# A change to a kernel

A Trainium2 kernel in Tile for eight cores. Each change is traced through the code before it is run; then its result is given, and at the end why.

## The inputs

From the reference program:

~~~python
kernel_name = 'mk_seq_postln_d1_jaxref_r8_e3c83c'
~~~

The reference program's inputs, by name, type and shape, before any split over the cores:

~~~text
L0_attn_hidden_states: bfloat16 [8, 512, 256]
L0_attn_W_qkvz: bfloat16 [256, 12288]
L0_attn_W_ba: bfloat16 [256, 64]
L0_attn_conv_weight: bfloat16 [8192, 4]
L0_attn_A_log: bfloat16 [32]
L0_attn_dt_bias: bfloat16 [32]
L0_attn_norm_weight: bfloat16 [128]
L0_attn_W_out: bfloat16 [4096, 256]
L0_ffn_W_up: bfloat16 [1024, 256]
L0_ffn_W_gate: bfloat16 [1024, 256]
L0_ffn_W_down: bfloat16 [256, 1024]
~~~

## The kernel

This version passes the check below.

~~~python
import concourse.bass as bass
import concourse.tile as tile
from concourse import mybir
BF = mybir.dt.bfloat16
F32 = mybir.dt.float32
ALU = mybir.AluOpType
AF = mybir.ActivationFunctionType
AX = mybir.AxisListType
NK, NV, D, S, C = 16, 32, 128, 512, 4
KHG = 2
NG = NK // KHG
HG = 2 * KHG
def input_shard_spec():
    return {"L0_attn_hidden_states": (("core_a", "core_b", "hbm"), None, None)}
def bc(ap, axis, n):
    a = ap.unsqueeze(axis)
    shp = list(a.shape)
    shp[axis] = n
    return a.to_broadcast(shp)
def kernel(tc, ins, outs):
    nc = tc.nc
    V, A, G, PE, SP = nc.vector, nc.scalar, nc.gpsimd, nc.tensor, nc.sync
    x_d = ins["L0_attn_hidden_states"]
    wq_d = ins["L0_attn_W_qkvz"]
    wba_d = ins["L0_attn_W_ba"]
    cw_d = ins["L0_attn_conv_weight"]
    al_d = ins["L0_attn_A_log"]
    dtb_d = ins["L0_attn_dt_bias"]
    nw_d = ins["L0_attn_norm_weight"]
    wo_d = ins["L0_attn_W_out"]
    wu_d, wg_d, wd_d = ins["L0_ffn_W_up"], ins["L0_ffn_W_gate"], ins["L0_ffn_W_down"]
    out = outs[0]
    from contextlib import ExitStack
    with ExitStack() as es:
        cst = es.enter_context(tc.tile_pool(name="cst", bufs=1))
        wrk = es.enter_context(tc.tile_pool(name="wrk", bufs=2))
        grp = es.enter_context(tc.tile_pool(name="grp", bufs=2))
        dr = es.enter_context(tc.tile_pool(name="dr", bufs=1, space=bass.MemoryType.DRAM))
        pp = es.enter_context(tc.tile_pool(name="pp", bufs=2, space=bass.MemoryType.PSUM))
        def ps(tag, dt=F32, n=512):
            if tag in "AB":
                tag = "F"
            return pp.tile([128, n], dt, tag=tag, name="ps" + tag, bufs={"F": 4, "I": 2, "S": 2}[tag])
        chain = [None]
        def ordered(i):
            if chain[0] is not None:
                tc.add_manual_dep(i.ins, chain[0].ins.name,
                                  mybir.DependencyInfo(mybir.DependencyClass.NoSync, mybir.DependencyReason.DATA),
                                  reason="act table order")
            chain[0] = i
            return i
        def after(i, j):
            if j is not None:
                tc.add_manual_dep(i.ins, j.ins.name,
                                  mybir.DependencyInfo(mybir.DependencyClass.NoSync, mybir.DependencyReason.DATA),
                                  reason="engine order")
            return i
        xtok = grp.tile([128, C, 256], BF, tag="og", name="xtok", bufs=3)
        SP.dma_start(xtok[:], x_d[0].rearrange("(c p) d -> p c d", p=128))
        wba = cst.tile([128, 2, 64], BF, name="wba")
        SP.dma_start(wba[:], wba_d.rearrange("(k p) n -> p k n", p=128))
        cwn = wrk.tile([64, 512], BF, tag="sq", name="cwn", bufs=4)
        SP.dma_start(cwn[:], cw_d.rearrange("(n p) j -> n (p j)", p=128))
        alog = cst.tile([32, 1], BF, name="alog")
        SP.dma_start(alog[:], al_d.rearrange("(h o) -> h o", o=1))
        dtb = cst.tile([32, 1], BF, name="dtb")
        SP.dma_start(dtb[:], dtb_d.rearrange("(h o) -> h o", o=1))
        nw = cst.tile([128, 1], BF, name="nw")
        SP.dma_start(nw[:], nw_d.rearrange("(h o) -> h o", o=1))
        wq_v = wq_d.rearrange("(k p) (h n) -> p k h n", p=128, h=NK)
        wo_v = wo_d.rearrange("(h p) n -> p h n", p=128)
        identf = cst.tile([128, 128], F32, name="identf")
        ident = cst.tile([128, 128], BF, name="ident")
        G.memset(identf[:], 1.0)
        G.affine_select(identf[:], identf[:], pattern=[[1, 128]], compare_op=ALU.is_equal,
                        fill=0.0, base=0, channel_multiplier=-1)
        V.tensor_copy(ident[:], identf[:])
        i32f = cst.tile([128, 32], F32, name="i32f")
        V.tensor_add(i32f[:], identf[:, 0:32], identf[:, 32:64])
        V.tensor_add(i32f[:], i32f[:], identf[:, 64:96])
        V.tensor_add(i32f[:], i32f[:], identf[:, 96:128])
        i32c = cst.tile([128, 32], BF, name="i32c")
        V.tensor_copy(i32c[:], i32f[:])
        eps6 = cst.tile([128, 1], F32, name="eps6")
        V.memset(eps6[:], 1e-6)
        eps5 = cst.tile([128, 1], F32, name="eps5")
        V.memset(eps5[:], 1e-5)
        mhalf = cst.tile([128, 2], F32, name="mhalf")
        V.memset(mhalf[:], -0.5)
        onesf = cst.tile([128, 128], F32, name="onesf")
        V.memset(onesf[:], 1.0)
        one1 = cst.tile([128, 1], F32, name="one1")
        V.memset(one1[:], 1.0)
        selq = cst.tile([128, 2, HG], BF, name="selq")
        V.memset(selq[:], 0.0)
        for kl in range(KHG):
            V.memset(selq[:, kl, 2 * kl:2 * kl + 2], 1.0)
        onesb = cst.tile([128, 128], BF, name="onesb")
        V.memset(onesb[:], 1.0)
        sel1 = cst.tile([128, 16], BF, name="sel1")
        V.memset(sel1[:], 0.0)
        V.memset(sel1[:, 8:9], 1.0)
        msk = cst.tile([128, 5, 32], BF, name="msk")
        blk = cst.tile([128, 6, 32], F32, name="blk")
        for li in range(6):
            b = 1 << li
            nb = 128 // b
            full = wrk.tile([128, 128], F32, tag="mfull", name="mfull")
            V.memset(full[:], 1.0)
            G.affine_select(full[:], full[:], pattern=[[-b, nb], [0, b]], compare_op=ALU.is_ge,
                            fill=0.0, base=0, channel_multiplier=1)
            G.affine_select(full[:], full[:], pattern=[[b, nb], [0, b]], compare_op=ALU.is_ge,
                            fill=0.0, base=b - 1, channel_multiplier=-1)
            V.tensor_add(blk[:, li, :], full[:, 0:32], full[:, 32:64])
            V.tensor_add(blk[:, li, :], blk[:, li, :], full[:, 64:96])
            V.tensor_add(blk[:, li, :], blk[:, li, :], full[:, 96:128])
        lowf = wrk.tile([128, 128], F32, tag="mfull", name="lowf")
        V.memset(lowf[:], 1.0)
        G.affine_select(lowf[:], lowf[:], pattern=[[-1, 128]], compare_op=ALU.is_ge,
                        fill=0.0, base=-1, channel_multiplier=1)
        low = cst.tile([128, 32], F32, name="low")
        for q in range(4):
            V.tensor_copy(low[32 * q:32 * q + 32, :], lowf[32 * q:32 * q + 32, 32 * q:32 * q + 32])
        for li in range(5):
            m0 = wrk.tile([128, 32], F32, tag="m0", name="m0")
            V.tensor_sub(m0[:], blk[:, li + 1, :], blk[:, li, :])
            V.tensor_mul(m0[:], m0[:], low[:])
            V.tensor_sub(msk[:, li, :], i32f[:], m0[:])
        cmask = cst.tile([128, C, 128], BF, name="cmask")
        V.memset(cmask[:], 0.0)
        G.affine_select(cmask[:], cmask[:], pattern=[[0, C], [1, 128]], compare_op=ALU.is_ge,
                        fill=-1e30, base=0, channel_multiplier=-1)
        Ls, Rs = [], []
        for i in range(2):
            L = cst.tile([128, S], BF, name="L%d" % i)
            R = cst.tile([128, S], BF, name="R%d" % i)
            V.memset(L[:], 1.0)
            V.memset(R[:], 1.0)
            Ls.append(L)
            Rs.append(R)
        xT = cst.tile([128, 2, S], BF, name="xT")
        for k in range(2):
            p = ps("B", BF)
            for c in range(C):
                PE.transpose(p[:, 128 * c:128 * c + 128], xtok[:, c, 128 * k:128 * k + 128], ident[:])
            V.tensor_copy(xT[:, k, :], p[:])
        cw = cst.tile([128, 64, 4], F32, name="cw")
        p = ps("B", BF)
        for j in range(4):
            PE.transpose(p[:, 64 * j:64 * j + 64], cwn[:, j:512:4], ident[0:64, 0:64])
        V.tensor_copy(cw[:].rearrange("p n j -> p j n"), p[:, 0:256].rearrange("p (j n) -> p j n", j=4))
        def project(w):
            p = ps("A")
            for k in range(2):
                PE.matmul(p[:], lhsT=w[:, k, :], rhs=xT[:, k, :], start=(k == 0), stop=(k == 1))
            return p
        npre = [0]
        def pre_tile(p):
            pre = wrk.tile([128, S + 4], BF, tag="pre", name="pre", bufs=3)
            G.memset(pre[:, 0:3], 0.0)
            if True:
                A.activation(pre[:, 3:3 + S], p[:], AF.Copy)
            else:
                V.tensor_copy(pre[:, 3:3 + S], p[:])
            npre[0] += 1
            return pre
        def diags(n):
            dg = wrk.tile([128, 4, 128], BF, tag="dg", name="dg", bufs=3)
            G.affine_select(dg[:], bc(cw[:, n, :], 2, 128), pattern=[[0, 4], [1, 128]], compare_op=ALU.is_equal,
                            fill=0.0, base=0, channel_multiplier=-1)
            return dg
        nwf = cst.tile([128, 1], F32, name="nwf")
        V.tensor_copy(nwf[:], nw[:])
        dtbf = cst.tile([32, 1], F32, name="dtbf")
        negA = cst.tile([32, 1], F32, name="negA")
        wbr = cst.tile([128, 2, 2, NK, 2], BF, name="wbr")
        onesr = cst.tile([32, 128], F32, name="onesr")
        GLBh = cst.tile([128, NV, C], F32, name="GLBh")
        GLB = GLBh[:].rearrange("p h c -> p c h")
        sS = cst.tile([128, C, NV], F32, name="sS")
        ktS = cst.tile([128, C, NV], F32, name="ktS")
        gdec = cst.tile([128, C, NV], F32, name="gdec")
        gl_d = dr.tile([32, C], F32, name="gl_d")
        hml_d = dr.tile([NV, 2, 3, S], BF, name="hml_d")
        eq_d = dr.tile([NV, S], BF, name="eq_d")
        mark = {"qkvz": None}
        def gates():
            V.tensor_copy(dtbf[:], dtb[:])
            ordered(A.activation(negA[:], alog[:], AF.Exp))
            V.tensor_scalar(negA[:], negA[:], -1.0, None, ALU.mult)
            for w in range(2):
                V.tensor_copy(wbr[:, :, w, :, :],
                              wba[:].rearrange("p k (h w) -> p k h w", w=4)[:, :, :, 2 * w:2 * w + 2])
            wbf = wbr[:].rearrange("p k w h r -> p k w (h r)")
            pa, pb = ps("S"), ps("S")
            for w, p_ in ((1, pa), (0, pb)):
                for k in range(2):
                    PE.matmul(p_[0:32, :], lhsT=wbf[:, k, w, :], rhs=xT[:, k, :], start=(k == 0), stop=(k == 1))
            ez = [grp.tile([128, 2, S], F32, tag="PA", name="e%d" % i, bufs=3) for i in range(2)]
            ab = ez[0][0:32, :, :]
            sp = ez[1][0:32, :, :]
            qq = grp.tile([128, S], F32, tag="ktok", name="qq")
            Q = qq[0:64, :]
            Gc = Q[0:32, :]
            V.tensor_scalar(ab[:, 0, :], pa[0:32, :], dtbf[:], None, ALU.add)
            V.tensor_scalar(ab[:, 1, :], pb[0:32, :], -1.0, None, ALU.mult)
            ordered(A.activation(sp, ab, AF.Abs))
            ordered(A.activation(sp, sp, AF.Exp, scale=-1.0))
            ordered(A.activation(sp, sp, AF.Ln, bias=one1[0:32, :]))
            V.scalar_tensor_tensor(sp, ab, 0.0, sp, ALU.max, ALU.add)
            tcc = sp[:, 0, :]
            V.tensor_scalar(tcc, tcc, negA[:], None, ALU.mult)
            V.memset(onesr[:], 1.0)
            for c in range(C):
                V.tensor_tensor_scan(Gc[:, 128 * c:128 * c + 128], onesr[:], tcc[:, 128 * c:128 * c + 128],
                                     0.0, ALU.mult, ALU.add)
            SP.dma_start(gl_d[:], Gc.rearrange("h (c t) -> h c t", c=C)[:, :, 127])
            SP.dma_start(GLBh[:], gl_d[:].unsqueeze(0).to_broadcast([128, NV, C]))
            V.scalar_tensor_tensor(Q[32:64, :], Gc, -1.0, sp[:, 1, :], ALU.mult, ALU.subtract)
            hml = grp.tile([64, 3, S], BF, tag="og", name="hml", bufs=3)
            rem = wrk.tile([64, S], F32, tag="rl", name="rem", bufs=1)[:]
            V.tensor_copy(hml[:, 0, :], Q)
            V.tensor_sub(rem, Q, hml[:, 0, :])
            V.tensor_copy(hml[:, 1, :], rem)
            V.tensor_sub(rem, rem, hml[:, 1, :])
            mark["hml"] = V.tensor_copy(hml[:, 2, :], rem)
            for q in range(2):
                SP.dma_start(hml_d[:, q], hml[32 * q:32 * q + 32, :, :])
            return Q
        def gates_b(Q):
            Gc = Q[0:32, :]
            eqs = wrk.tile([32, S], BF, tag="sq", name="eqs", bufs=4)
            ordered(A.activation(eqs[:], Gc, AF.Exp))
            SP.dma_start(eq_d[:], eqs[:])
            QT = grp.tile([128, C, 64], F32, tag="og", name="QT", bufs=3)
            p = ps("A")
            for c in range(C):
                PE.transpose(p[:, 64 * c:64 * c + 64], Q[:, 128 * c:128 * c + 128], identf[0:64, 0:64])
            A.copy(QT[:], p[:, 0:256].rearrange("p (c t) -> p c t", c=C))
            ordered(A.activation(sS[:], QT[:, :, 0:32], AF.Exp))
            V.tensor_scalar(sS[:], sS[:], -1.0, None, ALU.mult)
            V.tensor_add(ktS[:], GLB, QT[:, :, 32:64])
            ordered(A.activation(ktS[:], ktS[:], AF.Exp))
            ordered(A.activation(gdec[:], GLB, AF.Exp))
        bigbd = cst.tile([128, 5, 16, 128], BF, name="bigbd")
        TTFs = [bigbd[:, 0 + i] for i in range(2)]
        PBDs = [bigbd[:, 2 + i] for i in range(2)]
        TBD = bigbd[:, 4]
        TA = cst.tile([64, 16, 64], BF, name="TA")
        st = [dict() for _ in range(NG)]
        def load_w(g):
            wqk = wrk.tile([128, 2, KHG, 768], BF, tag="wqk", name="wqk")
            for k in range(2):
                (A if g < 2 else SP).dma_start(wqk[:, k], wq_v[:, k, KHG * g:KHG * g + KHG, :])
            st[g]["w"] = wqk
        def stage_qkvz(g, qk=True, vz=True):
            d = st[g]
            wqk = d["w"]
            if qk:
                kq = grp.tile([128, KHG, C, 2, 128], BF, tag="kq", name="kq", bufs=3)
                d["kq"] = kq
            if vz:
                v = grp.tile([128, C, HG, 128], BF, tag="v", name="v", bufs=3)
                zs = grp.tile([128, HG, S], BF, tag="zs", name="zs", bufs=3)
                d["v"], d["zs"] = v, zs
            sqs = []
            units = []
            for w, (off, t0) in enumerate(((128, NK), (0, 0)) if qk else ()):
                for kl in range(KHG):
                    units.append(("qk", kl, w, wqk[:, :, kl, off:off + 128], t0 + KHG * g + kl))
            for hl in range(HG if vz else 0):
                kl, r = hl // 2, hl % 2
                units.append(("v", hl, 0, wqk[:, :, kl, 256 + 128 * r:384 + 128 * r],
                              2 * NK + 2 * (KHG * g + kl) + r))
                units.append(("z", hl, 0, wqk[:, :, kl, 512 + 128 * r:640 + 128 * r], None))
            def proj(u):
                p = project(u[3])
                if u[0] == "z":
                    return p, None
                return pre_tile(p), diags(u[4])
            def conv(u, pre, dg):
                kind, a, w = u[0], u[1], u[2]
                if kind == "z":
                    ordered(A.activation(zs[:, a, :], pre[:], AF.Silu))
                    return
                p2 = ps("B")
                if kind == "qk":
                    for j in range(4):
                        PE.matmul(p2[:], lhsT=dg[:, j, :], rhs=pre[:, j:j + S], start=(j == 0), stop=(j == 3))
                    ordered(A.activation(kq[:, a, :, w, :], p2[:].rearrange("p (c t) -> p c t", c=C), AF.Silu))
                    sq = wrk.tile([128, C, 128], BF, tag="qsq" if w else "ksq", name="sq", bufs=2)
                    mark["sq"] = G.tensor_tensor(sq[:], kq[:, a, :, w, :], kq[:, a, :, w, :], ALU.mult)
                    sqs.append(sq)
                    return
                for c in range(C):
                    for j in range(4):
                        mark["qkvz"] = PE.matmul(p2[:, 128 * c:128 * c + 128], lhsT=pre[:, 128 * c + j:128 * c + j + 128],
                                  rhs=dg[:, j, :], start=(j == 0), stop=(j == 3))
                ordered(A.activation(v[:, :, a, :], p2[:].rearrange("p (c d) -> p c d", c=C), AF.Silu))
            prev = None
            for i, u in enumerate(units):
                cur = (u,) + proj(u)
                if prev is not None:
                    conv(*prev)
                prev = cur
                yield
            conv(*prev)
            if qk:
                d["ksq"], d["qsq"] = sqs[0:KHG], sqs[KHG:]
        def stage_qe(g):
            pq = ps("A")
            for j in range(KHG):
                PE.matmul(pq[0:HG, :], lhsT=selq[:, j, :], rhs=st[g]["qsq"][j][:],
                          start=(j == 0), stop=(j == KHG - 1))
            qe = wrk.tile([HG, S], BF, tag="qe", name="qe", bufs=4)
            V.tensor_scalar(qe[:], pq[0:HG, :], 1.28e-4, 1.28e-10, ALU.mult, ALU.add)
            st[g]["qe"] = qe
        def stage_norm(g):
            d = st[g]
            RK = wrk.tile([128, KHG, S], BF, tag="RK", name="RK", bufs=1)
            for kl in range(KHG):
                p = ps("A")
                PE.matmul(p[:], lhsT=onesb[:], rhs=d["ksq"][kl][:], start=True, stop=True)
                lk = wrk.tile([128, S], F32, tag="lk", name="lk", bufs=1)
                ordered(A.activation(lk[:], p[:], AF.Ln, bias=eps6[:]))
                ordered(A.activation(RK[:, kl, :], lk[:], AF.Exp, scale=-0.5))
                kv = d["kq"][:, kl, :, 0, :]
                V.tensor_mul(kv, kv, RK[:, kl, :].rearrange("p (c t) -> p c t", c=C))
                yield
        def stage_prep(g):
            d = st[g]
            kq = d["kq"]
            hs = slice(HG * g, HG * g + HG)
            EQ = grp.tile([128, HG, S], BF, tag="EQ", name="EQ")
            d["EQ"] = EQ
            SP.dma_start(EQ[:], eq_d[hs, :].unsqueeze(0).to_broadcast([128, HG, S]))
            for k in range(KHG):
                for r in range(2):
                    eq = EQ[:, 2 * k + r, :].rearrange("p (c t) -> p c t", c=C)
                    G.tensor_tensor(eq, eq, kq[:, k, :, 1, :], ALU.mult)
            ktok = grp.tile([128, C, KHG, 128], BF, tag="ktok", name="ktok")
            d["ktok"] = ktok
            for k in range(KHG):
                pt = ps("B", BF)
                for c in range(C):
                    PE.transpose(pt[:, 128 * c:128 * c + 128], kq[:, k, c, 0, :], ident[:])
                A.activation(ktok[:, :, k, :], pt[:].rearrange("p (c d) -> p c d", c=C), AF.Copy)
                yield
        def stage_rows(g):
            L, R = Ls[g % 2], Rs[g % 2]
            for hl in range(HG):
                b0 = 32 * hl
                SP.dma_start(L[b0 + 3:b0 + 6, :], hml_d[HG * g + hl, 1])
                SP.dma_start(R[b0:b0 + 3, :], hml_d[HG * g + hl, 0])
        def stage_e(g):
            d = st[g]
            kq = d["kq"]
            L, R = Ls[g % 2], Rs[g % 2]
            PM = grp.tile([128, C, HG, 128], BF, tag="PM", name="PM")
            PA = grp.tile([128, C, HG, 128], BF, tag="PA", name="PA", bufs=3)
            d["PM"], d["PA"] = PM, PA
            Es = []
            for k in range(KHG):
                pes = [ps("A") for r in range(2)]
                for r in range(2):
                    PE.matmul(pes[r][:], lhsT=ident[:], rhs=cmask[:].rearrange("p c t -> p (c t)"),
                              start=True, stop=False)
                for c in range(C):
                    for r in range(2):
                        b0 = 32 * (2 * k + r)
                        cs = slice(128 * c, 128 * c + 128)
                        PE.matmul(pes[r][:, cs], lhsT=L[b0:b0 + 6, cs], rhs=R[b0:b0 + 6, cs],
                                  start=False, stop=(c == C - 1), tile_position=(b0, 0))
                for r in range(2):
                    Eb = wrk.tile([128, C, 128], BF, tag="Eb", name="Eb", bufs=4)
                    ordered(A.activation(Eb[:], pes[r][:].rearrange("p (c t) -> p c t", c=C), AF.Exp))
                    Es.append(Eb)
                yield
            PMu = PM[:].rearrange("p c h t -> p (c h) t")
            PBD = PBDs[g % 2]
            for cp in range(2):
                c2 = slice(2 * cp, 2 * cp + 2)
                for k in range(KHG):
                    pk = ps("B")
                    pkv = pk[:].rearrange("p (c m t) -> p c m t", c=2, m=2)
                    for ci in range(2):
                        c = 2 * cp + ci
                        PE.matmul(pk[:, 256 * ci:256 * ci + 256], lhsT=kq[:, k, c, 0, :],
                                  rhs=kq[:, k, c, :, :], start=True, stop=True)
                    for r in range(2):
                        hl = 2 * k + r
                        V.tensor_mul(PM[:, c2, hl, :], pkv[:, :, 0, :], Es[hl][:, c2, :])
                        mark["e"] = V.tensor_mul(PA[:, c2, hl, :], pkv[:, :, 1, :], Es[hl][:, c2, :])
                    yield
                us = slice(8 * cp, 8 * cp + 8)
                for q in range(4):
                    qs = slice(32 * q, 32 * q + 32)
                    G.affine_select(PBD[qs, us, qs], PMu[qs, us, qs], pattern=[[0, 8], [1, 32]],
                                    compare_op=ALU.not_equal, fill=1.0, base=0, channel_multiplier=-1)
        NU = 2 * HG
        def stage_inv(g, hf):
            d = st[g]
            us = slice(NU * hf, NU * hf + NU)
            PMu = d["PM"][:].rearrange("p c h t -> p (c h) t")[:, us]
            PBD, TTF, TB, TAh = PBDs[g % 2][:, us], TTFs[g % 2][:, us], TBD[:, us], TA[:, us]
            uv = lambda p_: p_.rearrange("p (u t) -> p u t", u=NU)
            T = None
            for li in range(5):
                pr = ps("I")
                for u in range(NU):
                    PE.matmul(pr[:, 32 * u:32 * u + 32], lhsT=PBD[:, u, :], rhs=(i32c[:] if T is None else T[:, u, :]),
                              start=True, stop=True)
                Rm = wrk.tile([128, NU, 32], BF, tag="Rm", name="Rm", bufs=4)
                V.tensor_mul(Rm[:], uv(pr[:, 0:256]), bc(msk[:, li, :], 1, NU))
                if T is None:
                    T = Rm
                else:
                    pt = ps("I")
                    for u in range(NU):
                        PE.matmul(pt[:, 32 * u:32 * u + 32], lhsT=TB[:, u, :], rhs=Rm[:, u, :], start=True, stop=True)
                    T = wrk.tile([128, NU, 32], BF, tag="T", name="T", bufs=4)
                    A.activation(T[:], uv(pt[:, 0:256]), AF.Copy)
                TT = wrk.tile([128, NU, 32], BF, tag="TT", name="TT", bufs=4)
                V.transpose(TT[:].rearrange("p u t -> p (u t)"), T[:].rearrange("p u t -> p (u t)"))
                dst = TB if li < 4 else TTF
                for q in range(4):
                    qs = slice(32 * q, 32 * q + 32)
                    V.tensor_copy(dst[qs, :, qs], TT[qs, :, :])
                yield
            pa2 = ps("I")
            for u in range(NU):
                for q in (0, 2):
                    PE.matmul(pa2[32 * q + 32:32 * q + 64, 32 * u:32 * u + 32],
                              lhsT=PMu[32 * q:32 * q + 32, u, 32 * q + 32:32 * q + 64],
                              rhs=T[32 * q:32 * q + 32, u, :], start=True, stop=True,
                              tile_position=(32 * q, 32 * q + 32))
            V.tensor_copy(TAh[0:32, :, 0:32], T[0:32, :, :])
            V.tensor_copy(TAh[32:64, :, 32:64], T[32:64, :, :])
            yield
            A2 = wrk.tile([128, NU, 32], BF, tag="A2", name="A2", bufs=2)
            for q in (1, 3):
                A.activation(A2[32 * q:32 * q + 32, :, :], uv(pa2[32 * q:32 * q + 32, 0:256]), AF.Copy, scale=-1.0)
            po = ps("I")
            for u in range(NU):
                for q in (0, 2):
                    q1 = slice(32 * q + 32, 32 * q + 64)
                    if q == 0:
                        PE.matmul(po[q1, 32 * u:32 * u + 32], lhsT=TT[q1, u, :], rhs=A2[q1, u, :],
                                  start=True, stop=True, tile_position=(32 * q + 32, 32 * q + 32))
                    PE.matmul(po[32 * q:32 * q + 32, 32 * u:32 * u + 32], lhsT=A2[q1, u, :], rhs=TT[q1, u, :],
                              start=True, stop=True, tile_position=(32 * q + 32, 32 * q))
            A.activation(TAh[32:64, :, 0:32], uv(po[32:64, 0:256]), AF.Copy)
            for q in (2, 0):
                A.activation(TTF[32 * q:32 * q + 32, :, 32 * q + 32:32 * q + 64], uv(po[32 * q:32 * q + 32, 0:256]), AF.Copy)
            yield
            A3 = wrk.tile([128, NU, 64], BF, tag="A3", name="A3", bufs=2)
            for u4 in range(0, NU, 8):
                p3 = ps("I")
                for u in range(8):
                    PE.matmul(p3[64:128, 64 * u:64 * u + 64], lhsT=PMu[0:64, u4 + u, 64:128],
                              rhs=TAh[0:64, u4 + u, :], start=True, stop=True, tile_position=(0, 64))
                A.activation(A3[64:128, u4:u4 + 8, :], p3[64:128, :].rearrange("p (u t) -> p u t", u=8),
                             AF.Copy, scale=-1.0)
            for u4 in range(0, NU, 8):
                p4 = ps("I")
                for u in range(8):
                    PE.matmul(p4[0:64, 64 * u:64 * u + 64], lhsT=A3[64:128, u4 + u, :],
                              rhs=TTF[64:128, u4 + u, 64:128], start=True, stop=True, tile_position=(64, 0))
                A.activation(TTF[0:64, u4:u4 + 8, 64:128], p4[0:64, :].rearrange("p (u t) -> p u t", u=8), AF.Copy)
        def stage_scan(g):
            d = st[g]
            kq, k0 = d["kq"], 0
            v, zs, EQ, ktok, PA, TTF = d["v"], d["zs"], d["EQ"], d["ktok"], d["PA"], TTFs[g % 2]
            og = grp.tile([128, HG, S], BF, tag="og", name="og", bufs=3)
            d["og"] = og
            hs = slice(HG * g, HG * g + HG)
            Sst = None
            h4 = lambda p_: p_[:].rearrange("p (h d) -> p h d", h=HG)
            for c in range(C):
                if c < C - 1:
                    kt = wrk.tile([128, KHG, 2, 128], BF, tag="kt", name="kt")
                    G.tensor_tensor(kt[:], bc(ktok[:, c, :, :], 2, 2),
                                    bc(ktS[:, c, hs].rearrange("p (k r) -> p k r", r=2), 3, 128), ALU.mult)
                    if Sst is not None:
                        Sd = wrk.tile([128, HG, 128], BF, tag="Sd", name="Sd")
                        G.tensor_tensor(Sd[:], Sst[:], bc(gdec[:, c, hs], 2, 128), ALU.mult)
                if Sst is not None:
                    U = wrk.tile([128, HG, 128], BF, tag="U", name="U")
                    pk2 = ps("S")
                    for k in range(KHG):
                        PE.matmul(pk2[:, 256 * k:256 * k + 256], lhsT=kq[:, k0 + k, c, 0, :],
                                  rhs=Sst[:, 2 * k:2 * k + 2, :], start=True, stop=True)
                    V.tensor_mul(U[:], h4(pk2), bc(sS[:, c, hs], 2, 128))
                    V.tensor_add(U[:], U[:], v[:, c, :, :])
                    Uu = U[:]
                else:
                    Uu = v[:, c, :, :]
                yield
                vn = wrk.tile([128, HG, 128], BF, tag="vn", name="vn")
                pv = ps("S")
                for hl in range(HG):
                    PE.matmul(pv[:, 128 * hl:128 * hl + 128], lhsT=TTF[:, c * HG + hl, :], rhs=Uu[:, hl, :],
                              start=True, stop=True)
                A.copy(vn[:], h4(pv))
                if c < C - 1:
                    Sn = wrk.tile([128, HG, 128], BF, tag="Sn", name="Sn")
                    p5 = ps("S")
                    for hl in range(HG):
                        PE.matmul(p5[:, 128 * hl:128 * hl + 128], lhsT=kt[:, hl // 2, hl % 2, :], rhs=vn[:, hl, :],
                                  start=True, stop=True)
                    if Sst is None:
                        A.activation(Sn[:], h4(p5), AF.Copy)
                    else:
                        V.tensor_add(Sn[:], h4(p5), Sd[:])
                p6 = ps("S")
                for hl in range(HG):
                    o6 = p6[:, 128 * hl:128 * hl + 128]
                    if Sst is not None:
                        PE.matmul(o6, lhsT=Sst[:, hl, :], rhs=EQ[:, hl, 128 * c:128 * c + 128], start=True, stop=False)
                    PE.matmul(o6, lhsT=vn[:, hl, :], rhs=PA[:, c, hl, :], start=(Sst is None), stop=True)
                V.tensor_mul(og[:, :, 128 * c:128 * c + 128], h4(p6), zs[:, :, 128 * c:128 * c + 128])
                if c < C - 1:
                    Sst = Sn
                yield
        def stage_out(g):
            og = st[g]["og"]
            hs = slice(HG * g, HG * g + HG)
            wo = wrk.tile([128, HG, 256], BF, tag="wo", name="wo", bufs=1)
            SP.dma_start(wo[:], wo_v[:, hs, :])
            pss = ps("A")
            for hl in range(HG):
                sq = wrk.tile([128, S], BF, tag="sq", name="sq", bufs=4)
                V.tensor_mul(sq[:], og[:, hl, :], og[:, hl, :])
                PE.matmul(pss[0:HG, :], lhsT=sel1[:, 8 - hl:8 - hl + HG], rhs=sq[:], start=(hl == 0), stop=(hl == HG - 1))
            rl = wrk.tile([HG, S], F32, tag="rl", name="rl", bufs=1)
            rli = V.scalar_tensor_tensor(rl[:], pss[0:HG, :], 1.0 / 128.0, st[g]["qe"][:], ALU.mult, ALU.add)
            after(V.tensor_scalar(wo[:], wo[:], nwf[:], None, ALU.mult), rli)
            ordered(A.activation(rl[:], rl[:], AF.Ln))
            rb_ = wrk.tile([HG, S], BF, tag="rb_", name="rb_", bufs=1)
            ordered(A.activation(rb_[:], rl[:], AF.Exp, scale=-0.5))
            r_d = dr.tile([HG, S], BF, tag="r_d", name="r_d", bufs=2)
            SP.dma_start(r_d[:], rb_[:])
            RB = grp.tile([128, HG, S], BF, tag="RB", name="RB", bufs=1)
            SP.dma_start(RB[:], r_d[:].unsqueeze(0).to_broadcast([128, HG, S]))
            st[g]["RB"], st[g]["wo"] = RB, wo
        def stage_out2(g):
            og, RB, wo = st[g]["og"], st[g]["RB"], st[g]["wo"]
            for hl in range(HG):
                V.tensor_mul(og[:, hl, :], og[:, hl, :], RB[:, hl, :])
            for t2 in range(2):
                py = ps("B")
                for t in range(2):
                    tk = 2 * t2 + t
                    for hl in range(HG):
                        after(PE.matmul(py[:, 256 * t:256 * t + 256], lhsT=og[:, hl, 128 * tk:128 * tk + 128],
                                        rhs=wo[:, hl, :], start=(hl == 0), stop=(hl == HG - 1)), mark["qkvz"])
                V.tensor_add(yacc[:, 2 * t2:2 * t2 + 2, :], yacc[:, 2 * t2:2 * t2 + 2, :],
                             py[:].rearrange("p (t d) -> p t d", t=2))
                yield
        def exp_set():
            ordered(A.preload_act_table_set("natural_log_exp_and_others"))
        def lag(gen, n):
            for _ in range(n):
                yield
            yield from gen
        def weave(*gens):
            gens = [[g, n, 0] for g, n in gens]
            while gens:
                x = min(gens, key=lambda t: (t[2] + 0.5) / t[1])
                x[2] += 1
                try:
                    next(x[0])
                except StopIteration:
                    gens.remove(x)
        def scan_steps(gen, n):
            for _ in range(n):
                next(gen)
                yield
        def run(gen):
            for _ in gen:
                pass
        def fill(i):
            stage_qe(i)
            if i + 1 < NG:
                yield from stage_qkvz(i + 1)
            if i + 2 < NG:
                load_w(i + 2)
            if 3 <= i:
                yield from stage_out2(i - 3)
            yield from stage_prep(i)
            exp_set()
            if i == NG - 1:
                yield from out_direct(i - 2)
            if i + 1 < NG:
                stage_rows(i + 1)
                yield from stage_norm(i + 1)
                yield from stage_e(i + 1)
            if 2 <= i < NG - 1:
                stage_out(i - 2)
                yield
        wugT = cst.tile([128, 2, 2, 1024], BF, name="wugT")
        wuT, wgT = wugT[:, 0], wugT[:, 1]
        wdT = cst.tile([128, 8, 256], BF, name="wdT")
        fsc = cst.tile([128, 3], F32, name="fsc")
        sgd = cst.tile([128, 1], F32, name="sgd")
        def ffn_load():
            wun = grp.tile([128, 8, 256], BF, tag="og", name="wun", bufs=3)
            SP.dma_start(wun[:], wu_d.rearrange("(e p) d -> p e d", p=128))
            wgn = grp.tile([128, 8, 256], BF, tag="og", name="wgn", bufs=3)
            SP.dma_start(wgn[:], wg_d.rearrange("(e p) d -> p e d", p=128))
            wdn = grp.tile([128, 2, 1024], BF, tag="og", name="wdn", bufs=3)
            SP.dma_start(wdn[:], wd_d.rearrange("(k p) e -> p k e", p=128))
            return wun, wgn, wdn
        def ffn_prep(wun, wgn, wdn):
            pieces = [wun[:, 2 * j:2 * j + 2, :] for j in range(4)] + [wgn[:, 2 * j:2 * j + 2, :] for j in range(4)] + \
                     [wdn[:, :, 256 * j:256 * j + 256] for j in range(4)]
            asum = cst.tile([128, 12], F32, name="asum")
            for j, t in enumerate(pieces):
                V.tensor_reduce(asum[:, j:j + 1], t, axis=AX.XY, op=ALU.add, apply_absolute_value=True)
                yield
            p = ps("A")
            PE.matmul(p[:, 0:12], lhsT=onesf[:], rhs=asum[:], start=True, stop=True)
            ftot = cst.tile([128, 3], F32, name="ftot")
            V.tensor_reduce(ftot[:], p[:, 0:12].rearrange("p (m j) -> p m j", m=3), axis=AX.X, op=ALU.add)
            V.tensor_scalar(fsc[:], ftot[:], 1.0 / 262144.0, 1e-8, ALU.mult, ALU.add)
            fth = cst.tile([128, 3], F32, name="fth")
            fthn = cst.tile([128, 3], F32, name="fthn")
            V.tensor_scalar(fth[:], fsc[:], 0.5, None, ALU.mult)
            V.tensor_scalar(fthn[:], fsc[:], -0.5, None, ALU.mult)
            V.tensor_mul(sgd[:], fsc[:, 1:2], fsc[:, 2:3])
            yield
            for j, t in enumerate(pieces):
                m = j // 4
                pos = wrk.tile([128, 2, 256], BF, tag="sq", name="pos", bufs=4)
                V.tensor_scalar(pos[:], t, fth[:, m:m + 1], None, ALU.is_gt)
                V.tensor_scalar(t, t, fthn[:, m:m + 1], None, ALU.is_lt)
                V.tensor_sub(t, pos[:], t)
                p = ps("B", BF)
                for a in range(2):
                    for b in range(2):
                        src = t[:, b, 128 * a:128 * a + 128]
                        PE.transpose(p[:, 256 * a + 128 * b:256 * a + 128 * b + 128], src, ident[:])
                pv = p[:, 0:512].rearrange("p (a x) -> p a x", a=2)
                if m < 2:
                    A.activation((wuT, wgT)[m][:, :, 256 * (j % 4):256 * (j % 4) + 256], pv, AF.Copy)
                else:
                    A.activation(wdT[:, 2 * (j % 4):2 * (j % 4) + 2, :], pv, AF.Copy)
                yield
        yacc = cst.tile([128, C, 256], F32, name="yacc")
        V.tensor_copy(yacc[:], xtok[:])
        load_w(0)
        exp_set()
        gs = gates()
        V.memset(bigbd[:, 2], 0.0)
        run(stage_qkvz(0, vz=False))
        exp_set()
        stage_rows(0)
        gates_b(gs)
        run(stage_norm(0))
        run(stage_e(0))
        for i in (4, 3, 0, 1):
            after(G.memset(bigbd[:, i], 0.0), mark["sq"])
        G.memset(TA[:], 0.0)
        load_w(1)
        fw = ffn_load()
        run(stage_qkvz(0, qk=False))
        tl = {}
        gl = NG - 1
        rsel = cst.tile([HG, HG, 128], BF, name="rsel")
        after(V.memset(rsel[:], 128.0), mark["hml"])
        G.affine_select(rsel[:], rsel[:], pattern=[[1, HG], [0, 128]], compare_op=ALU.is_equal,
                        fill=0.0, base=0, channel_multiplier=-1)
        def rms(p, sq, dst):
            lr = wrk.tile([128, S], F32, tag="lk", name="lr", bufs=1)
            ordered(A.activation(lr[:], p[:], AF.Ln, scale=1.0 / 128.0))
            ordered(A.activation(sq, lr[:], AF.Exp, scale=-0.5))
            V.tensor_mul(dst, dst, sq.rearrange("p (h t) -> p h t", h=dst.shape[1]) if len(dst.shape) == 3 else sq)
        def load_wo(g):
            wo = wrk.tile([128, HG, 256], BF, tag="wo", name="wo", bufs=1)
            SP.dma_start(wo[:], wo_v[:, HG * g:HG * g + HG, :])
            i = V.tensor_scalar(wo[:], wo[:], nwf[:], None, ALU.mult)
            return wo, i
        def out_direct(g):
            og = st[g]["og"]
            wo, wi = load_wo(g)
            for hl in range(HG):
                sq = wrk.tile([128, S], BF, tag="sq", name="sqd", bufs=4)
                A.activation(sq[:], og[:, hl, :], AF.Square)
                p = ps("A")
                PE.matmul(p[:], lhsT=onesb[:], rhs=sq[:], start=True, stop=False)
                PE.matmul(p[:], lhsT=rsel[:, hl, :], rhs=st[g]["qe"][:], start=False, stop=True)
                rms(p, sq[:], og[:, hl, :])
                yield
            for t2 in range(2):
                py = ps("B")
                for t in range(2):
                    tk = 2 * t2 + t
                    for hl in range(HG):
                        PE.matmul(py[:, 256 * t:256 * t + 256], lhsT=og[:, hl, 128 * tk:128 * tk + 128],
                                  rhs=wo[:, hl, :], start=(hl == 0), stop=(hl == HG - 1))
                V.tensor_add(yacc[:, 2 * t2:2 * t2 + 2, :], yacc[:, 2 * t2:2 * t2 + 2, :],
                             py[:].rearrange("p (t d) -> p t d", t=2))
                yield
        st6 = cst.tile([128, 2, C, 6], F32, name="st6")
        mv = cst.tile([128, 2, C, 2], F32, name="mv")
        rs = cst.tile([128, 2, C, 1], F32, name="rs")
        def out_chunk(c):
            og = st[gl]["og"]
            ogc = og[:, :, 128 * c:128 * c + 128]
            sq = wrk.tile([128, HG, 128], BF, tag="sq", name="sqc", bufs=4)
            V.tensor_mul(sq[:], ogc, ogc)
            p = ps("A")
            PE.matmul(p[:], lhsT=onesb[:], rhs=sq[:], start=True, stop=False)
            for hl in range(HG):
                PE.matmul(p[:, 128 * hl:128 * hl + 128], lhsT=rsel[:, hl, :],
                          rhs=st[gl]["qe"][:, 128 * c:128 * c + 128], start=False, stop=(hl == HG - 1))
            rms(p, sq[:].rearrange("p h t -> p (h t)"), ogc)
            py = ps("B")
            for hl in range(HG):
                PE.matmul(py[:, 0:256], lhsT=og[:, hl, 128 * c:128 * c + 128], rhs=tl['wo7'][:, hl, :],
                          start=(hl == 0), stop=(hl == HG - 1))
            V.tensor_add(yacc[:, c, :], yacc[:, c, :], py[:, 0:256])
        def layernorm(dst, src, which, hf):
            cs = slice(2 * hf, 2 * hf + 2)
            for c in range(2 * hf, 2 * hf + 2):
                V.bn_stats(st6[:, which, c, :], src[:, c, :])
                V.bn_aggr(mv[:, which, c, :], st6[:, which, c, :])
            G.tensor_scalar(rs[:, which, cs], mv[:, which, cs, 1:2], 1e-5, None, ALU.add)
            G.tensor_tensor(rs[:, which, cs], rs[:, which, cs], mhalf[:, 0:2].unsqueeze(2), ALU.pow)
            for c in range(2 * hf, 2 * hf + 2):
                V.tensor_scalar(dst[:, c, :], src[:, c, :], mv[:, which, c, 0:1], rs[:, which, c, :],
                                ALU.subtract, ALU.mult)
        def ffn(hf):
            cs = slice(2 * hf, 2 * hf + 2)
            V.tensor_copy(tl['h1b'][:, cs], tl['h1'][:, cs])
            p = ps("A", BF)
            for k in range(2):
                for c in range(2):
                    PE.transpose(p[:, 256 * k + 128 * c:256 * k + 128 * c + 128],
                                 tl['h1b'][:, 2 * hf + c, 128 * k:128 * k + 128], ident[:])
            hT = wrk.tile([128, 2, 256], BF, tag="sq", name="hT", bufs=4)
            V.tensor_copy(hT[:], p[:].rearrange("p (k t) -> p k t", k=2))
            hid = grp.tile([128, 8, 256], BF, tag="zs", name="hid", bufs=3)
            for e2 in range(4):
                pu, pg = ps("A"), ps("B")
                for p_, w_ in ((pu, wuT), (pg, wgT)):
                    for e in range(2):
                        for k in range(2):
                            PE.matmul(p_[:, 256 * e:256 * e + 256],
                                      lhsT=w_[:, k, 256 * e2 + 128 * e:256 * e2 + 128 * e + 128],
                                      rhs=hT[:, k, :], start=(k == 0), stop=(k == 1))
                su = wrk.tile([128, S], BF, tag="sq", name="su", bufs=4)
                ordered(A.activation(su[:], pu[:], AF.Silu, scale=fsc[:, 0:1]))
                V.tensor_mul(hid[:, 2 * e2:2 * e2 + 2, :].rearrange("p e t -> p (e t)"), pg[:], su[:])
                yield
            py = ps("S")
            for t in range(2):
                for e in range(8):
                    PE.matmul(py[:, 256 * t:256 * t + 256], lhsT=hid[:, e, 128 * t:128 * t + 128],
                              rhs=wdT[:, e, :], start=(e == 0), stop=(e == 7))
            V.scalar_tensor_tensor(tl['y2'][:, cs].rearrange("p t d -> p (t d)"), py[:], sgd[:],
                                   tl['h1'][:, cs].rearrange("p t d -> p (t d)"), ALU.mult, ALU.add)
        def gather(hf):
            cs = slice(2 * hf, 2 * hf + 2)
            every = bigbd[:, 2 - 2 * hf:4 - 2 * hf].rearrange("p a u t -> p (a u t)").rearrange("p (r f) -> p r f", r=8)
            with tc.collective(replica_groups=[list(range(8))], shared_outs=[every], sems=1) as cc:
                (recv,) = cc.sems
                cc.remote_dma_broadcast_einops(every, tl['fin'][:, cs].rearrange("p c d -> p (c d)"), remote_sem=recv,
                                               repeat="R p f -> S p R f")
                cc.wait_inc(recv, 16, acquire=[every])
            for r in range(8):
                eng = SP if r % 2 == 0 else A
                eng.dma_start(out[r].rearrange("(c p) d -> p c d", p=128)[:, cs, :],
                              every[:, r, :].rearrange("p (c d) -> p c d", c=2))
        for i in range(NG):
            last = i == NG - 1
            parts = [(stage_inv(i, 0), 8), (lag(stage_inv(i, 1), 2 if last else 0), 10 if last else 8)]
            if i >= 1:
                parts.append((stage_scan(i - 1), 8))
            if i == 0:
                parts.append((ffn_prep(*fw), 26))
            parts.append((fill(i), 26 if not last else 11))
            weave(*parts)
        scan = stage_scan(gl)
        weave((out_direct(gl - 1), 6), (scan_steps(scan, 4), 4))
        tl["wo7"], _ = load_wo(gl)
        for n, (b, t) in dict(h1=("v", F32), y2=("v", F32), h1b=("PM", BF), fin=("PM", BF)).items():
            tl[n] = grp.tile([128, C, 256], t, tag=b, name=n, bufs=3 if b == "v" else 2)
        out_chunk(0)
        out_chunk(1)
        layernorm(tl["h1"], yacc, 0, 0)
        weave((ffn(0), 5), (scan, 4))
        exp_set()
        out_chunk(2)
        out_chunk(3)
        layernorm(tl["h1"], yacc, 0, 1)
        layernorm(tl["fin"], tl["y2"], 1, 0)
        gather(0)
        run(ffn(1))
        layernorm(tl["fin"], tl["y2"], 1, 1)
        gather(1)
~~~

## The check

Each version is built for the chip and then run in the instruction-level simulator with its race detector on. The run must end, and the outputs must be finite and agree with the reference within bounds. A version can fail by a data race, a semaphore race, a deadlock, NaN or inf, wrong values, a read of memory that it has not written, or a refusal by the build. The simulator fills memory that was never written with NaN and refuses most reads of bytes that still belong to an earlier tile. Tile gives a tile its slot at its first write; tiles of one tag take their slots in the order in which the code first writes them, while other ready work may be reordered; a deadlock over slots is found when the kernel is built.

## Change 1, to the kernel above

~~~diff
--- before.py
+++ after.py
@@ -604,16 +604,20 @@
         fsc = cst.tile([128, 3], F32, name="fsc")
         sgd = cst.tile([128, 1], F32, name="sgd")
         def ffn_load():
-            wun = grp.tile([128, 8, 256], BF, tag="og", name="wun", bufs=3)
-            SP.dma_start(wun[:], wu_d.rearrange("(e p) d -> p e d", p=128))
-            wgn = grp.tile([128, 8, 256], BF, tag="og", name="wgn", bufs=3)
-            SP.dma_start(wgn[:], wg_d.rearrange("(e p) d -> p e d", p=128))
-            wdn = grp.tile([128, 2, 1024], BF, tag="og", name="wdn", bufs=3)
-            SP.dma_start(wdn[:], wd_d.rearrange("(k p) e -> p k e", p=128))
-            return wun, wgn, wdn
-        def ffn_prep(wun, wgn, wdn):
-            pieces = [wun[:, 2 * j:2 * j + 2, :] for j in range(4)] + [wgn[:, 2 * j:2 * j + 2, :] for j in range(4)] + \
-                     [wdn[:, :, 256 * j:256 * j + 256] for j in range(4)]
+            pieces = []
+            for b in range(2):
+                wn = wrk.tile([128, 6, 2, 256], BF, tag="wqk", name="wn")
+                for a in range(6):
+                    j = 6 * b + a
+                    if j < 8:
+                        w_, q = (wu_d, j) if j < 4 else (wg_d, j - 4)
+                        src = w_[256 * q:256 * q + 256, :].rearrange("(e p) d -> p e d", p=128)
+                    else:
+                        src = wd_d[:, 256 * (j - 8):256 * (j - 8) + 256].rearrange("(k p) e -> p k e", p=128)
+                    SP.dma_start(wn[:, a], src)
+                    pieces.append(wn[:, a])
+            return pieces
+        def ffn_prep(pieces):
             asum = cst.tile([128, 12], F32, name="asum")
             for j, t in enumerate(pieces):
                 V.tensor_reduce(asum[:, j:j + 1], t, axis=AX.XY, op=ALU.add, apply_absolute_value=True)
@@ -631,7 +635,7 @@
             yield
             for j, t in enumerate(pieces):
                 m = j // 4
-                pos = wrk.tile([128, 2, 256], BF, tag="sq", name="pos", bufs=4)
+                pos = wrk.tile([128, 2, 256], BF, tag=("ksq", "qsq")[j % 2], name="pos", bufs=2)
                 V.tensor_scalar(pos[:], t, fth[:, m:m + 1], None, ALU.is_gt)
                 V.tensor_scalar(t, t, fthn[:, m:m + 1], None, ALU.is_lt)
                 V.tensor_sub(t, pos[:], t)
@@ -662,7 +666,6 @@
             after(G.memset(bigbd[:, i], 0.0), mark["sq"])
         G.memset(TA[:], 0.0)
         load_w(1)
-        fw = ffn_load()
         run(stage_qkvz(0, qk=False))
         tl = {}
         gl = NG - 1
@@ -777,25 +780,37 @@
             parts = [(stage_inv(i, 0), 8), (lag(stage_inv(i, 1), 2 if last else 0), 10 if last else 8)]
             if i >= 1:
                 parts.append((stage_scan(i - 1), 8))
-            if i == 0:
-                parts.append((ffn_prep(*fw), 26))
+            if last:
+                prep = ffn_prep(ffn_load())
+                parts.append((scan_steps(prep, 18), 18))
             parts.append((fill(i), 26 if not last else 11))
             weave(*parts)
-        scan = stage_scan(gl)
-        weave((out_direct(gl - 1), 6), (scan_steps(scan, 4), 4))
-        tl["wo7"], _ = load_wo(gl)
+        od, scan = out_direct(gl - 1), stage_scan(gl)
+        def tail():
+            for c in range(C):
+                next(scan)
+                if c < 3:
+                    next(od)
+                next(scan)
+                if c < 3:
+                    next(od)
+                if c == 2:
+                    for _ in od:
+                        pass
+                    tl["wo7"], _ = load_wo(gl)
+                if c == 3:
+                    out_chunk(0)
+                    out_chunk(1)
+                yield
+        weave((tail(), 4), (prep, 8))
         for n, (b, t) in dict(h1=("v", F32), y2=("v", F32), h1b=("PM", BF), fin=("PM", BF)).items():
             tl[n] = grp.tile([128, C, 256], t, tag=b, name=n, bufs=3 if b == "v" else 2)
-        out_chunk(0)
-        out_chunk(1)
         layernorm(tl["h1"], yacc, 0, 0)
-        weave((ffn(0), 5), (scan, 4))
-        exp_set()
         out_chunk(2)
         out_chunk(3)
         layernorm(tl["h1"], yacc, 0, 1)
+        weave((ffn(0), 5), (lag(ffn(1), 1), 6))
         layernorm(tl["fin"], tl["y2"], 1, 0)
         gather(0)
-        run(ffn(1))
         layernorm(tl["fin"], tl["y2"], 1, 1)
         gather(1)
~~~

### Trace

1. The hunks, in order.
   - `ffn_load`: three `og` tiles become two `wn` tiles `[128,6,2,256]` under tag `wqk` (pool `wrk`, two slots), filled by 12 SP DMAs.
   - `ffn_prep(pieces)`: takes the list; `pos` moves from tag `sq` to `ksq`/`qsq` (two slots each).
   - `fw = ffn_load()` is removed from the prologue.
   - Main loop: the prep leaves i=0; at i=7 the load is issued and 18 prep steps are woven in.
   - `tail()` interleaves scan 7, `out_direct(6)`, `load_wo(7)` and out_chunks 0 and 1, woven with the rest of `prep`.
   - End: out_chunks 2 and 3 come before the FFN, both `ffn` halves are woven, `exp_set()` is removed, and `gather(0)` follows both halves.

2. Shapes of the load. For j=0, `wu_d[0:256,:]` as `(e p) d -> p e d` is [128,2,256]. Old piece 0 was `wun[:, 0:2, :]`, the same rows. For j=5, q=1 gives rows 256..511 of `wg_d`, old `wgn[:, 2:4]`. For j=11, `wd_d[:, 768:1024]` gives [128,2,256], old `wdn[:, :, 768:1024]`. The target `wn[:, a]` is [128,2,256]. Order stays u, g, d, so `m = j // 4` holds. `wn` is 6·2·256·2 = 6144 bytes; `wqk` is 2·2·768·2 = 6144 bytes, so the tag does not grow.

3. Does a `wn` tile overwrite weights still needed? `load_w(i + 2)` last runs at i=5, for g=7. `stage_qkvz(i + 1)` for g=7 runs in fill(6), so every projection that reads the tiles of g=6 and g=7 is traced before iteration 7. The two `wn` tiles come next in the tag, and their first DMAs wait only on earlier matmuls. No later `load_w` needs the slots. Each piece is written by its own DMA before `V.tensor_reduce` reads it. Closed.

4. Does `pos` collide with live squares? `pos` is 1024 bytes, as is `sq` `[128,C,128]`. The `ksq` tiles of group 7 are read in `stage_norm(7)`, within fill(6). The `qsq` tiles are read by `stage_qe(7)`, the first thing fill(7) does. In the weave fill(7) first runs at key 0.5/11 = 0.045; the prep's first `pos` is its 14th step, at 13.5/18 = 0.75. So both readers precede, and the slots free without depending on `pos`. Each `pos` is dead after `V.tensor_sub` in its own step. Closed.

5. Generator counts. `ffn_prep` yields 12 + 1 + 12 = 25 times. `scan_steps(prep, 18)` takes 18, leaving seven yields and the end for `weave(..., (prep, 8))`, which runs until both generators finish. `wugT`, `wdT`, `fsc` and `sgd` are therefore all written before `ffn` is traced. `scan_steps` holds `prep` without closing it. `stage_scan` yields 2·4 = 8 times and `tail` calls `next(scan)` eight times; all of chunk 3 is traced before the eighth yield. `out_direct` yields 4 + 2 = 6; three trips of two make six, and the `for` drains the end. No stray StopIteration.

6. `tail` order. At c=2 `od` is finished, so the `wo` tile (one slot) of group 6 has had its last matmul traced before `load_wo(gl)` writes. At c=3 out_chunks 0 and 1 run after the scan's writes `og[:, :, 0:256]`, and `tl["wo7"]` exists. Their in-place scaling touches columns no later scan step reads. `yacc` has received groups 5 and 6 by then, so `layernorm(h1, yacc, 0, 0)` reads complete chunks 0 and 1; out_chunks 2 and 3 precede the second half.

7. The `og` tag without the FFN tiles: xtok, hml, QT, then og0 onward. og6 follows og3, whose reader `stage_out2(3)` is in fill(6). og7 follows og4, whose `stage_out2(4)` is in fill(7), before the tail. Closed.

8. PSUM tag `F`, four banks. Each prep step takes one bank and evacuates it by `A.activation` before its yield; `out_direct` and `out_chunk` likewise finish with their banks inside a step. No bank is held across a yield by these pieces, so no circular wait over the banks alone arises.

9. The woven FFN halves. Keys: lag 0.083, ffn0 0.1, ffn1 starts at 0.25, then they alternate. The `sq` tag (four slots) sees hT0, su00, hT1, su10, su01, su11, and so on to su13. Question: can su01 be starved, since hT0 and hT1 both live until e2=3? They hold two slots; su00 and su10 hold the others and are released by their own `V.tensor_mul` into `hid`, traced earlier. With slots taken from the pool of free ones, su01 takes su00's. A strict rotation would give su01 hT0's slot, and with `pu`/`pg` taking `F` two at a time that would lock; but allocation works from a free pool. Four `F` banks carry two steps' `pu`/`pg`, each released by `su` and the multiply. `py` uses `S`, two banks, one per half. Closes on free-slot allocation.

10. Other FFN tiles. `hid` takes the `zs` slots of groups 5 and 6, whose scans are done. h1 and y2 take `v` slots of groups 5 and 6; h1b and fin take `PM` slots read last by `stage_inv`. ffn(0) writes y2 and h1b at `0:2`, ffn(1) at `2:4`.

11. Activation tables. The removed `exp_set()` restored the log/exp set after the Silu of ffn(0), for out_chunks 2 and 3. Those now run before any FFN Silu, and only Silu follows. The Trainium skill (ScalarE: Activation LUTs) says a back-end pass puts a load before each activation needing one. The `ordered` chain follows code order, so its own edges make no cycle.

12. Gathers. `gather(0)` receives into `bigbd[:, 2:4]` (the PBDs, last read by `stage_inv`), `gather(1)` into `bigbd[:, 0:2]` (TTFs, last read by scan 7, finished in the tail). `fin[:, 2:4]` is written while `fin[:, 0:2]` may be in flight: disjoint. The `recv` waits are unchanged.

13. Weighing. No unwritten read, stale slot or changed arithmetic was found. The riskiest new access is su01's first write under tag `sq` while hT0 and hT1 are both held, closed by `V.tensor_mul(hid..., pg[:], su[:])`, which frees su00. The forecast is a pass; the residual risk is a slot deadlock at that point.

Verdict before the run: it passes the check (chance of passing: 83 in 100).

### Result

The version passed the check.

## Why change 1 passed

A near version deadlocked:

~~~text
concourse.bass_interp.DeadlockException: Deadlock detected!
Tile wo_7323 (needed by I-7324, InstDMACopy from kernel.py::678) is waiting for a slot of tag 'wo' (without tag= or offset=, a tile's tag is its name) of pool 'wrk' (bufs=1); all of that tag's slots are held by wo_7311.
If the tiles on a line above must be live at the same time, raise bufs= for their tag or give some of them another tag.
Core 0, ins I-7325, InstTensorScalarPtr from kernel.py::679 deadlocked waiting for instruction I-7324, InstDMACopy from kernel.py::678 to complete in instruction I-7325
[cut]
~~~

From that version to this one (the hunks that bear on the fault; 3 others are left out):

~~~diff
--- before.py
+++ after.py
@@ -590,4 +590,6 @@
             yield from stage_prep(i)
             exp_set()
+            if i == NG - 1:
+                yield from out_direct(i - 2)
             if i + 1 < NG:
                 stage_rows(i + 1)
@@ -776,24 +781,36 @@
             if i >= 1:
                 parts.append((stage_scan(i - 1), 8))
-            if i == 0:
-                parts.append((ffn_prep(*fw), 26))
-            parts.append((fill(i), 26 if not last else 5))
+            if last:
+                prep = ffn_prep(ffn_load())
+                parts.append((scan_steps(prep, 18), 18))
+            parts.append((fill(i), 26 if not last else 11))
             weave(*parts)
-        scan = stage_scan(gl)
-        weave((out_direct(gl - 2), 6), (out_direct(gl - 1), 6), (scan_steps(scan, 4), 4))
-        tl["wo7"], _ = load_wo(gl)
+        od, scan = out_direct(gl - 1), stage_scan(gl)
+        def tail():
+            for c in range(C):
+                next(scan)
+                if c < 3:
+                    next(od)
+                next(scan)
+                if c < 3:
+                    next(od)
+                if c == 2:
+                    for _ in od:
+                        pass
+                    tl["wo7"], _ = load_wo(gl)
+                if c == 3:
+                    out_chunk(0)
+                    out_chunk(1)
+                yield
+        weave((tail(), 4), (prep, 8))
         for n, (b, t) in dict(h1=("v", F32), y2=("v", F32), h1b=("PM", BF), fin=("PM", BF)).items():
             tl[n] = grp.tile([128, C, 256], t, tag=b, name=n, bufs=3 if b == "v" else 2)
-        out_chunk(0)
-        out_chunk(1)
         layernorm(tl["h1"], yacc, 0, 0)
-        weave((ffn(0), 5), (scan, 4))
-        exp_set()
         out_chunk(2)
         out_chunk(3)
         layernorm(tl["h1"], yacc, 0, 1)
+        weave((ffn(0), 5), (lag(ffn(1), 1), 6))
         layernorm(tl["fin"], tl["y2"], 1, 0)
         gather(0)
-        run(ffn(1))
         layernorm(tl["fin"], tl["y2"], 1, 1)
         gather(1)
~~~

The tightest place is tag `wo`, `bufs=1`. Four loads use it late: the `wo` of `stage_out(4)` in fill(6), those of `out_direct(5)` and `out_direct(6)`, then `load_wo(gl)`. Each must follow its predecessor's last `rhs=wo[:, hl, :]` matmul.

Here fill(7) runs `stage_out2(4)` before `yield from out_direct(i - 2)`. `weave(*parts)` exhausts fill(7) before `od` is first advanced. At c == 2, `for _ in od: pass` ends group 6 before `load_wo(gl)`. The kernel before the change was also serial: the same `yield from`, then a weave in which only `out_direct(gl - 1)` uses `wo`; its other generator is the scan.

The near version wove `(out_direct(gl - 2), 6), (out_direct(gl - 1), 6)`. Both load `wo` at the start of their first step, ahead of the work of four heads and two output halves. The message shows `wo_7323` waiting while `wo_7311` holds the only slot, and I-7325, a tensor-scalar like the one in `load_wo`, waiting for DMA I-7324. Likely the first generator's matmuls could not finish and release the slot; the rest of the message is cut.

The deciding rule comes from the message: tiles that must be live at the same time need more slots of their tag, or some of them another tag.

On a chip. No chip run of this version is shown, and a pass in the simulator leaves that open.

The trace in hindsight. The forecast was right. Step 6 closes the last handover of `wo`: `od` is drained before `load_wo(gl)`. It did not name the handover `out_direct(5)` to `out_direct(6)`, which is the pair that the near version wove together.

Step 8 is false in "Each prep step takes one bank and evacuates it by `A.activation`". The first 12 steps take no bank, and the 13th takes one that `V.tensor_reduce` reads; only the 12 `pos` steps fit those words. No bank crosses a yield, and the `wo` handovers are serial here, so its conclusion stands.

Step 9 rested on free-slot allocation for `sq`; the pass settles that the ten tiles (two `hT`, eight `su`) sharing its four slots do not lock.

To carry over. When generators that load a tile of a one-slot tag are rewoven, check that each generator's last read of that tile is traced before the next one's first write, including the handover between loop iterations.
